# Attention output normalisation and residual add split into eight-head groups, with one query/key transpose moved within its slot

A Trainium2 kernel in raw Bass, reviewed for correctness before it was run.

## The reference

~~~python
import numpy as np
import jax
import jax.numpy as jnp
def _softmax(x, axis=-1):
    return jax.nn.softmax(x, axis=axis)
def _gelu(x):
    return jax.nn.gelu(x, approximate=True)
def _silu(x):
    return jax.nn.silu(x)
def _sigmoid(x):
    return jax.nn.sigmoid(x)
def _layernorm(x, axis=-1, eps=1e-05):
    m = jnp.mean(x, axis=axis, keepdims=True)
    v = jnp.var(x, axis=axis, keepdims=True)
    return (x - m) / jnp.sqrt(v + eps)
def _scatter_add(tgt, idx, src, axis=0):
    return tgt.at[idx].add(src)
def _segment_sum(src, seg, n):
    return jax.ops.segment_sum(src, seg, n)
kernel_name = 'mk_macaron_d2_jaxref_r8_3030d6'
def setup_inputs(seed: int=0):
    np.random.seed(seed)
    _w = jnp.asarray
    def _L0_attn_setup():
        import jax, jax.numpy as jnp
        import numpy as np
        EPS = 1e-08
        def _l2norm(v):
            return v / (jnp.linalg.norm(v, axis=-1, keepdims=True) + EPS)
        key = jax.random.key(seed)
        k1, k2, k3, k4 = jax.random.split(key, 4)
        B, T, C = (2, 256, 256)
        scale = 1.0 / np.sqrt(C)
        return {'x': jax.random.normal(k1, (B, T, C), dtype=jnp.float32), 'wq': jax.random.normal(k2, (C, C), dtype=jnp.float32) * scale, 'wk': jax.random.normal(k3, (C, C), dtype=jnp.float32) * scale, 'wv': jax.random.normal(k4, (C, C), dtype=jnp.float32) * scale, 'tau': jnp.ones((1,), dtype=jnp.float32), 'nu': jnp.ones((1,), dtype=jnp.float32)}
    _L0_attn_in = _L0_attn_setup()
    def _L0_ffn_setup():
        import jax, jax.numpy as jnp
        import numpy as np
        B, S, H = (4, 128, 256)
        E, K, I, SI = (16, 4, 176, 704)
        def _silu_mul(gu, inter):
            return jax.nn.silu(gu[:, :inter]) * gu[:, inter:]
        key = jax.random.key(seed)
        ks = jax.random.split(key, 7)
        s = 0.02
        return {'hidden_states': jax.random.normal(ks[0], (B, S, H), jnp.float32), 'gate_w': jax.random.normal(ks[1], (E, H), jnp.float32) * s, 'expert_gate_up': jax.random.normal(ks[2], (E, 2 * I, H), jnp.float32) * s, 'expert_down': jax.random.normal(ks[3], (E, H, I), jnp.float32) * s, 'shared_gate_up': jax.random.normal(ks[4], (2 * SI, H), jnp.float32) * s, 'shared_down': jax.random.normal(ks[5], (H, SI), jnp.float32) * s, 'shared_gate_vec': jax.random.normal(ks[6], (1, H), jnp.float32) * s}
    _L0_ffn_in = _L0_ffn_setup()
    def _L1_attn_setup():
        import jax, jax.numpy as jnp
        import numpy as np
        B_, L_, D_MODEL = (2, 512, 256)
        EXPAND, HEADDIM, DCONV = (2, 64, 4)
        INNER = EXPAND * D_MODEL
        NHEADS = INNER // HEADDIM
        key = jax.random.key(seed)
        ks = jax.random.split(key, 8)
        f32 = jnp.float32
        return {'hidden_states': jax.random.normal(ks[0], (B_, L_, D_MODEL), f32), 'in_proj_w': jax.random.normal(ks[1], (INNER, D_MODEL), f32) * 0.02, 'gate_proj_w': jax.random.normal(ks[2], (INNER, D_MODEL), f32) * 0.02, 'out_proj_w': jax.random.normal(ks[3], (D_MODEL, INNER), f32) * 0.02, 'conv_w': jax.random.normal(ks[4], (INNER, DCONV), f32) * 0.02, 'conv_b': jnp.zeros((INNER,), f32), 'dt_w': jax.random.normal(ks[5], (NHEADS, HEADDIM), f32) * 0.02, 'dt_b': jnp.zeros((NHEADS,), f32), 'A_log': jnp.zeros((NHEADS, HEADDIM), f32), 'Bp': jax.random.normal(ks[6], (NHEADS, HEADDIM), f32) * 0.02, 'Cp': jax.random.normal(ks[7], (NHEADS, HEADDIM), f32) * 0.02, 'Dp': jnp.ones((NHEADS, HEADDIM), f32)}
    _L1_attn_in = _L1_attn_setup()
    def _L1_ffn_setup():
        import jax, jax.numpy as jnp
        import numpy as np
        NUM_EXPERTS = 32
        TOP_K = 8
        THRESHOLD = 0.8
        HIDDEN = 256
        INTER = 96
        key = jax.random.key(seed)
        k1, k2, k3, k4 = jax.random.split(key, 4)
        hidden_states = jax.random.normal(k1, (2, 128, HIDDEN), jnp.float32)
        gate_weight = jax.random.normal(k2, (NUM_EXPERTS, HIDDEN), jnp.float32) * 0.02
        gate_up_proj = jax.random.normal(k3, (NUM_EXPERTS, 2 * INTER, HIDDEN), jnp.float32) * 0.02
        down_proj = jax.random.normal(k4, (NUM_EXPERTS, HIDDEN, INTER), jnp.float32) * 0.02
        return {'hidden_states': hidden_states, 'gate_weight': gate_weight, 'gate_up_proj': gate_up_proj, 'down_proj': down_proj}
    _L1_ffn_in = _L1_ffn_setup()
    _d = {'L0_attn_x': _L0_attn_in['x'], 'L0_attn_wq': _L0_attn_in['wq'], 'L0_attn_wk': _L0_attn_in['wk'], 'L0_attn_wv': _L0_attn_in['wv'], 'L0_attn_tau': _L0_attn_in['tau'], 'L0_attn_nu': _L0_attn_in['nu'], 'L0_ffn_gate_w': _L0_ffn_in['gate_w'], 'L0_ffn_expert_gate_up': _L0_ffn_in['expert_gate_up'], 'L0_ffn_expert_down': _L0_ffn_in['expert_down'], 'L0_ffn_shared_gate_up': _L0_ffn_in['shared_gate_up'], 'L0_ffn_shared_down': _L0_ffn_in['shared_down'], 'L0_ffn_shared_gate_vec': _L0_ffn_in['shared_gate_vec'], 'L1_attn_in_proj_w': _L1_attn_in['in_proj_w'], 'L1_attn_gate_proj_w': _L1_attn_in['gate_proj_w'], 'L1_attn_out_proj_w': _L1_attn_in['out_proj_w'], 'L1_attn_conv_w': _L1_attn_in['conv_w'], 'L1_attn_conv_b': _L1_attn_in['conv_b'], 'L1_attn_dt_w': _L1_attn_in['dt_w'], 'L1_attn_dt_b': _L1_attn_in['dt_b'], 'L1_attn_A_log': _L1_attn_in['A_log'], 'L1_attn_Bp': _L1_attn_in['Bp'], 'L1_attn_Cp': _L1_attn_in['Cp'], 'L1_attn_Dp': _L1_attn_in['Dp'], 'L1_ffn_gate_weight': _L1_ffn_in['gate_weight'], 'L1_ffn_gate_up_proj': _L1_ffn_in['gate_up_proj'], 'L1_ffn_down_proj': _L1_ffn_in['down_proj']}
    _x0 = _d['L0_attn_x']
    _d['L0_attn_x'] = jax.random.normal(jax.random.fold_in(jax.random.key(seed), 1), (4, 256, 256), dtype=_x0.dtype)
    del _x0
    return _d
def reference(L0_attn_x, L0_attn_wq, L0_attn_wk, L0_attn_wv, L0_attn_tau, L0_attn_nu, L0_ffn_gate_w, L0_ffn_expert_gate_up, L0_ffn_expert_down, L0_ffn_shared_gate_up, L0_ffn_shared_down, L0_ffn_shared_gate_vec, L1_attn_in_proj_w, L1_attn_gate_proj_w, L1_attn_out_proj_w, L1_attn_conv_w, L1_attn_conv_b, L1_attn_dt_w, L1_attn_dt_b, L1_attn_A_log, L1_attn_Bp, L1_attn_Cp, L1_attn_Dp, L1_ffn_gate_weight, L1_ffn_gate_up_proj, L1_ffn_down_proj):
    def _L0_attn_ref(x, wq, wk, wv, tau, nu):
        import jax, jax.numpy as jnp
        import numpy as np
        EPS = 1e-08
        def _l2norm(v):
            return v / (jnp.linalg.norm(v, axis=-1, keepdims=True) + EPS)
        B, T, C = x.shape
        H = 16
        D = C // H
        q = (x @ wq.T).reshape(B, T, H, D).transpose(0, 2, 1, 3)
        k = (x @ wk.T).reshape(B, T, H, D).transpose(0, 2, 1, 3)
        v = (x @ wv.T).reshape(B, T, H, D).transpose(0, 2, 1, 3)
        q, k, v = (_l2norm(q), _l2norm(k), _l2norm(v))
        scores = jnp.einsum('bhqd,bhkd->bhqk', q, k) * tau[0]
        causal = jnp.tril(jnp.ones((T, T), dtype=bool))
        scores = jnp.where(causal, scores, -jnp.inf)
        p = jax.nn.softmax(scores, axis=-1)
        out = jnp.einsum('bhqk,bhkd->bhqd', p, v)
        out = out.transpose(0, 2, 1, 3).reshape(B, T, C)
        return out * nu[0]
    def _L0_ffn_ref(hidden_states, gate_w, expert_gate_up, expert_down, shared_gate_up, shared_down, shared_gate_vec):
        import jax, jax.numpy as jnp
        import numpy as np
        B, S, H = (4, 128, 256)
        E, K, I, SI = (16, 4, 176, 704)
        def _silu_mul(gu, inter):
            return jax.nn.silu(gu[:, :inter]) * gu[:, inter:]
        orig_shape = hidden_states.shape
        x = hidden_states.reshape(-1, H)
        router_logits = x @ gate_w.T
        routing_probs = jax.nn.softmax(router_logits.astype(jnp.float32), axis=-1)
        topk_w, topk_idx = jax.lax.top_k(routing_probs, K)
        topk_w = topk_w / topk_w.sum(axis=-1, keepdims=True)
        topk_w = topk_w.astype(x.dtype)
        combine = (jax.nn.one_hot(topk_idx, E, dtype=x.dtype) * topk_w[..., None]).sum(1)
        shared = _silu_mul(x @ shared_gate_up.T, SI) @ shared_down.T
        shared = shared * jax.nn.sigmoid(x @ shared_gate_vec.T)
        def step(acc, ew):
            w_gu, w_d, cw = ew
            h = _silu_mul(x @ w_gu.T, I)
            return (acc + h @ w_d.T * cw[:, None], None)
        acc0 = jnp.zeros_like(x)
        sparse, _ = jax.lax.scan(step, acc0, (expert_gate_up, expert_down, combine.T))
        return (shared + sparse).reshape(orig_shape)
    def _L1_attn_ref(hidden_states, in_proj_w, gate_proj_w, out_proj_w, conv_w, conv_b, dt_w, dt_b, A_log, Bp, Cp, Dp):
        import jax, jax.numpy as jnp
        import numpy as np
        B_, L_, D_MODEL = (2, 512, 256)
        EXPAND, HEADDIM, DCONV = (2, 64, 4)
        INNER = EXPAND * D_MODEL
        NHEADS = INNER // HEADDIM
        B, L, _ = hidden_states.shape
        proj = hidden_states @ in_proj_w.T
        gate = jax.nn.sigmoid(hidden_states @ gate_proj_w.T)
        xp = jnp.pad(proj, ((0, 0), (DCONV - 1, 0), (0, 0)))
        conv = conv_b
        for k in range(DCONV):
            conv = conv + xp[:, k:k + L, :] * conv_w[:, k]
        conv = jax.nn.silu(conv)
        X = conv.reshape(B, L, NHEADS, HEADDIM)
        dt = jnp.einsum('blhp,hp->blh', X, dt_w) + dt_b
        dt = jax.nn.softplus(dt)
        A = -jnp.exp(A_log)
        decay = jnp.exp(dt[..., None] * A)
        drive = dt[..., None] * Bp * X
        def step(s, xs):
            d_t, b_t = xs
            s = d_t * s + b_t
            return (s, s)
        s0 = jnp.zeros((B, NHEADS, HEADDIM), X.dtype)
        _, states = jax.lax.scan(step, s0, (jnp.moveaxis(decay, 1, 0), jnp.moveaxis(drive, 1, 0)))
        states = jnp.moveaxis(states, 0, 1)
        y = Cp * states + Dp * X
        combined = y.reshape(B, L, INNER) * gate
        return combined @ out_proj_w.T
    def _L1_ffn_ref(hidden_states, gate_weight, gate_up_proj, down_proj):
        import jax, jax.numpy as jnp
        import numpy as np
        NUM_EXPERTS = 32
        TOP_K = 8
        THRESHOLD = 0.8
        HIDDEN = 256
        INTER = 96
        B, S, H = hidden_states.shape
        x = hidden_states.reshape(-1, H)
        logits = x @ gate_weight.T
        probs = jax.nn.softmax(logits.astype(jnp.float32), axis=-1).astype(logits.dtype)
        top_vals, top_idx = jax.lax.top_k(probs, TOP_K)
        renorm = top_vals / jnp.clip(jnp.sum(top_vals, axis=-1, keepdims=True), 1e-12)
        cum = jnp.cumsum(renorm, axis=-1)
        num_keep = jnp.minimum(jnp.sum((cum < THRESHOLD).astype(jnp.int32), axis=-1) + 1, TOP_K)
        active = jnp.arange(TOP_K)[None, :] < num_keep[:, None]
        rw = top_vals * active.astype(top_vals.dtype)
        rw = rw / jnp.clip(jnp.sum(rw, axis=-1, keepdims=True), 1e-12)
        combine = jnp.sum(jax.nn.one_hot(top_idx, NUM_EXPERTS, dtype=rw.dtype) * rw[..., None], axis=1)
        def body(acc, params):
            w_gu, w_d, ce = params
            gu = x @ w_gu.T
            g, u = jnp.split(gu, 2, axis=-1)
            h = jax.nn.silu(g) * u
            return (acc + h @ w_d.T * ce[:, None], None)
        out, _ = jax.lax.scan(body, jnp.zeros_like(x), (gate_up_proj, down_proj, combine.T))
        return out.reshape(B, S, H)
    x = L0_attn_x
    x = x + 0.5 * _L0_ffn_ref(_layernorm(x, axis=-1), L0_ffn_gate_w, L0_ffn_expert_gate_up, L0_ffn_expert_down, L0_ffn_shared_gate_up, L0_ffn_shared_down, L0_ffn_shared_gate_vec)
    x = x + _L0_attn_ref(_layernorm(x, axis=-1), L0_attn_wq, L0_attn_wk, L0_attn_wv, L0_attn_tau, L0_attn_nu)
    x = x + 0.5 * _L0_ffn_ref(_layernorm(x, axis=-1), L0_ffn_gate_w, L0_ffn_expert_gate_up, L0_ffn_expert_down, L0_ffn_shared_gate_up, L0_ffn_shared_down, L0_ffn_shared_gate_vec)
    x = x + 0.5 * _L1_ffn_ref(_layernorm(x, axis=-1), L1_ffn_gate_weight, L1_ffn_gate_up_proj, L1_ffn_down_proj)
    x = x + _L1_attn_ref(_layernorm(x, axis=-1), L1_attn_in_proj_w, L1_attn_gate_proj_w, L1_attn_out_proj_w, L1_attn_conv_w, L1_attn_conv_b, L1_attn_dt_w, L1_attn_dt_b, L1_attn_A_log, L1_attn_Bp, L1_attn_Cp, L1_attn_Dp)
    x = x + 0.5 * _L1_ffn_ref(_layernorm(x, axis=-1), L1_ffn_gate_weight, L1_ffn_gate_up_proj, L1_ffn_down_proj)
    return x
_drawn_inputs = setup_inputs
def setup_inputs(seed=0):
    import zlib
    import numpy as np
    out = dict(_drawn_inputs(seed))
    spreads = {'L1_attn_conv_b': (0.0, 0.626),
     'L1_attn_dt_b': (0.0, 2.0),
     'L1_attn_A_log': (0.0, 2.0),
     'L1_attn_Dp': (1.0, 0.6)}
    factors = {'L0_attn_wq': 18.686,
     'L0_attn_wk': 6.259,
     'L0_ffn_gate_w': 8.0,
     'L0_ffn_expert_gate_up': 7.877,
     'L0_ffn_expert_down': 7.87,
     'L0_ffn_shared_gate_up': 4.009,
     'L0_ffn_shared_down': 4.005,
     'L0_ffn_shared_gate_vec': 8.0,
     'L1_attn_in_proj_w': 8.0,
     'L1_attn_gate_proj_w': 8.0,
     'L1_attn_out_proj_w': 4.534,
     'L1_attn_conv_w': 8.0,
     'L1_attn_dt_w': 64.0,
     'L1_attn_Bp': 31.081,
     'L1_attn_Cp': 39.433,
     'L1_ffn_gate_weight': 8.0,
     'L1_ffn_gate_up_proj': 8.0,
     'L1_ffn_down_proj': 8.0}
    for name, (base, spread) in spreads.items():
        noise = np.random.default_rng([zlib.crc32(name.encode()), seed]).standard_normal(out[name].shape)
        drawn = base * np.exp(spread * noise) if base else spread * noise
        out[name] = jnp.asarray(drawn.astype(out[name].dtype))
    for name, factor in factors.items():
        out[name] = (out[name] * factor).astype(out[name].dtype)
    return out
~~~

## The kernel before

This version passed the check below.

Parts that the change does not touch are left out, as marked.

~~~python
from contextlib import ExitStack
import concourse.bass as bass
from concourse import mybir
F32 = mybir.dt.float32
F16 = mybir.dt.float16
I32 = mybir.dt.int32
ALU = mybir.AluOpType
ACT = mybir.ActivationFunctionType
AX = mybir.AxisListType
ds = bass.ds
P = 128
B, T, D = 4, 256, 256
TILES = B * T // P
KC = D // P
HALVES = 2
HT = TILES // HALVES
HN = HT * P
EPS = 1e-5
E0, K0, I0, SI0 = 16, 4, 176, 704
E1, K1, I1 = 32, 8, 96
KEEP = 0.8
EP = 32
PARTS = 3
NCH0 = -(-(E0 * I0 + SI0) // P)
NCH1 = E1 * I1 // P
CW = 2 * KC * P + D
HEADS, HD = 16, 16
INNER, TAPS, SHEADS = 512, 4, 8
CC = INNER // P
WCH0 = NCH0 + KC * 3 * D // CW
WCH1 = NCH1 + (KC * 2 * INNER + CC * D) // CW
SLOTS = 4
NV = TAPS + 5
W_SCALE = 256.0
C_SCALE = 4096.0
BIG = 3.0e38
FFN_STAGES = (0, 2, 3, 5)
ATTN_STAGE, SSM_STAGE = 1, 4
PASSES = len(FFN_STAGES) * HALVES
NCH = [NCH0] * 4 + [NCH1] * 4
BASE = [sum(NCH[:r]) for r in range(PASSES)]
LAG = 2
SEL_CUT = 12
PRE = -1
GAPS = {PRE: 6}
def make_plan():
    plan = {}
    lns = []
    def put(r, c, name, arg, pos="B"):
        n = NCH[r] if r >= 0 else GAPS[r]
        if c >= n:
            r, c = r + 1, c - n
        plan.setdefault((r, c), []).append((name, arg, pos))
    def ln(s, h, r, c):
        n = len(lns)
        lns.append((s, h))
        put(r, c, "ln_stats", n)
        put(r, c, "ln_pow", n)
        put(r, c + 1, "ln_xn", n)
        if n == 0:
            put(r, c + 1, "first_weights", 0)
        put(r, c + 2, "ln_turn", n, "A")
        put(r, c + 2, "ln_hi", n, "A")
        put(r, c + 2, "ln_lo", n)
        return c + 3
    def route(q, r, c):
        put(r, c, "logits", q, "A")
        put(r, c, "route_top", q)
        put(r, c, "route_exp", q)
        if q >= 4:
            c += 1
            put(r, c, "route_keep", q)
        put(r, c + 1, "route_weights", q)
        put(r, c + 2, "route_parts", q)
        put(r, c + 3, "c_turn", q, "A")
        put(r, c + 3, "c_copy", q, "A")
    def attn(h, r):
        def at(name, *slots):
            for t, (c, pos) in enumerate(slots):
                put(r, c, name, 4 * h + t, pos)
        at("qkv", (4, "A"), (4, "B"), (5, "A"), (5, "B"))
        at("qkv_copy", (4, "A"), (4, "B"), (5, "A"), (5, "B"))
        at("qkv_square", (4, "B"), (5, "A"), (5, "B"), (6, "A"))
        at("qkv_sum", (5, "A"), (5, "B"), (6, "A"), (6, "B"))
        for n, slots in enumerate(((5, 5, 6, 7), (8, 9, 10, 10))):
            for name, c in zip(("norm_start", "norm_step", "norm_step", "norm_end"), slots):
                put(r, c, name, 2 * h + n)
        at("q_lo", (8, "B"), (9, "B"), (11, "B"), (12, "B"))
        at("qkv_scale", (8, "A"), (8, "B"), (11, "A"), (11, "B"))
        at("qkv_hi", (8, "A"), (9, "A"), (11, "A"), (12, "A"))
        at("k_lo", (8, "B"), (9, "B"), (11, "B"), (12, "B"))
        at("qk_turn", (9, "A"), (10, "A"), (12, "A"), (13, "A"))
        at("q_copy", (9, "B"), (10, "A"), (12, "B"), (13, "A"))
        at("k_copy", (9, "B"), (10, "B"), (12, "B"), (13, "B"))
        for i in range(8):
            n = 16 * h + 2 * i
            c = 14 + i
            put(r, c, "scores", n, "A")
            put(r, c, "p_exp", n, "A")
            put(r, c, "p_lo", n)
            put(r, c, "scores", n + 1)
            put(r, c, "p_exp", n + 1)
            put(r, c + 1, "p_lo", n + 1, "A")
            put(r, c + 1, "pv", n)
            put(r, c + 1, "pv", n + 1)
            put(r, c + 1, "o_copy", n // 2)
            if i % 4 == 3:
                put(r, c + 1, "o_add", 2 * h + i // 4)
        return 22
    def ssm(h, r):
        for cc in range(CC):
            n = CC * h + cc
            put(r, 4 + cc, "proj", n)
            put(r, 5 + cc, "x_pad", n, "A")
            put(r, 5 + cc, "g_tanh", n, "A")
            put(r, 6 + cc, "x_tanh", n, "A")
            put(r, 6 + cc, "x_silu", n)
        for cc in range(CC):
            put(r, 5 + cc, "x_conv", CC * h + cc)
            put(r, 6 + cc, "z", CC * h + cc)
        put(r, 10, "sp_arg", h, "A")
        put(r, 10, "sp_exp", h, "A")
        put(r, 10, "sp_one", h)
        put(r, 11, "sp_ln", h, "A")
        put(r, 11, "sp_dt", h)
        put(r, 11, "x_skip", CC * h)
        for cc in range(CC):
            n = CC * h + cc
            put(r, 12 + cc, "dt_spread", n, "A")
            put(r, 12 + cc, "decay", n, "A")
            put(r, 12 + cc, "scan", n)
            put(r, 12 + cc, "y", n)
            if cc + 1 < CC:
                put(r, 12 + cc, "x_skip", n + 1)
            put(r, 13 + cc, "y_hi", n, "A")
            put(r, 13 + cc, "y_lo", n, "A")
            put(r, 13 + cc, "out_proj", n)
        put(r, 17, "ssm_add", h, "A")
        return 17
    route(0, PRE, ln(0, 0, PRE, 0))
    route(1, 0, ln(0, 1, 0, 4))
    for h, r in ((0, 1), (1, 2)):
        put(r, 1, "ffn_add", r - 1)
        ln(1, h, r, 1)
        c = attn(h, r)
        route(2 + h, r, ln(2, h, r, c))
    put(3, 1, "ffn_add", 2)
    route(4, 3, ln(3, 0, 3, 4))
    put(4, 1, "ffn_add", 3)
    route(5, 4, ln(3, 1, 4, 4))
    for h, r in ((0, 5), (1, 6)):
        put(r, 1, "ffn_add", r - 1)
        ln(4, h, r, 1)
        c = ssm(h, r)
        route(6 + h, r, ln(5, h, r, c))
    put(7, 1, "ffn_add", 6)
    return plan, lns
def build(nc, x_in, w0_in, w1_in, rw_in, sel0_in, sel1_in, const_in, tau_in, nu_in, vec_in,
          dtw_in, dtb_in, head_in, out):
    plan, lns = make_plan()
    ctx = ExitStack()
    with ctx:
        def sb(name, shape, dt=F32):
            return ctx.enter_context(nc.sbuf_tensor(name, shape, dt))
        def sem(name):
            return ctx.enter_context(nc.semaphore(name))
        x = sb("x", [P, TILES, D])
        whi = sb("whi", [P, WCH0 * CW], F16)
        wlo = sb("wlo", [P, WCH0 * CW], F16)
        stage = sb("stage", [P, SLOTS, CW])
        sel = sb("sel", [PARTS * EP, NCH0 * P], F16)
        xn = sb("xn", [P, HT, D])
        xhi = sb("xhi", [P, KC, HALVES * HN], F16)
# ... lines 174 to 210 left out
        SCR = 12384
        scr = sb("scr", [P, SCR])
        at = [0]
        def carve(n32):
            at[0] += n32
            assert at[0] <= SCR, at[0]
            return scr[:, at[0] - n32:at[0]]
        VW = 2 * (HD + 1)
        raw01 = carve(2 * 3 * D)
        osum = scr[:, 0:2 * HEADS * VW].rearrange("p (t h c) -> p t h c", t=2, c=VW)
        parts = carve(2 * 2 * HEADS * 64 // 2)
        q4 = parts[:, 0:1024].bitcast(F16).rearrange("p (t h s d) -> p t h s d", t=2, s=4, d=HD)
        k4 = parts[:, 1024:2048].bitcast(F16).rearrange("p (t h s d) -> p t h s d", t=2, s=4, d=HD)
        q4f = q4.rearrange("p t h s d -> p t (h s d)")
        k4f = k4.rearrange("p t h s d -> p t (h s d)")
        q4T = carve(2 * 8 * T // 2).bitcast(F16).rearrange("p (b r n) -> p b r n", b=2, n=T)
        k4T = carve(2 * 8 * T // 2).bitcast(F16).rearrange("p (b r n) -> p b r n", b=2, n=T)
        vaug = carve(4 * HEADS * VW // 2).bitcast(F16).rearrange("p (t h c) -> p t h c", t=4, c=VW)
        prob = carve(2 * 768)
        squares = prob[:, 0:768]
# ... lines 231 to 237 left out
        plo = [part4(k, 768) for k in range(4)]
        onum = carve(2 * HEADS * (HD + 1)).rearrange("p (t h c) -> p t h c", t=2, c=HD + 1)
        ss = sb("ss", [P, 2, 48])
        newton = sb("newton", [P, 3, 96])
        rnorm = sb("rnorm", [P, 2, 96])
        orec = sb("orec", [P, 2 * HEADS])
        tau = sb("tau", [P, 1])
        nu = sb("nu", [P, 1])
        ntau = sb("ntau", [P, 1])
        at[0] = 0
        vec = sb("vec", [P, CC, NV])
        dtw = sb("dtw", [P, CC, SHEADS])
# ... lines 250 to 256 left out
        sp = carve(8 * HN).rearrange("p (b n) -> p b n", b=8)
        at[0] -= 7 * HN
        decay = carve(HN)
        drive = carve(HN)
# ... lines 261 to 266 left out
        DT = 0
        ps = ctx.enter_context(nc.psum_tensor("ps", [P, 8, 512], F32))
        G_BANK, U_BANK, F_BANK, ACC = 0, 1, 2, 3
# ... lines 270 to 288 left out
        down_done = sem("down_done")
        x_added = [sem(f"x_added{h}") for h in range(HALVES)]
        qkv_ready, raw_done, sq_done, ss_done = sem("qkv_ready"), sem("raw_done"), sem("sq_done"), sem("ss_done")
        rnorm_done, scaled, qkv_his = sem("rnorm_done"), sem("scaled"), sem("qkv_his")
        k_los, q_los, qk_turned = sem("k_los"), sem("q_los"), sem("qk_turned")
        q_copied, k_copied = sem("q_copied"), sem("k_copied")
        s_ready, p_exped, p_his, p_los = sem("s_ready"), sem("p_exped"), sem("p_his"), sem("p_los")
        pv_done, o_copied, o_step = sem("pv_done"), sem("o_copied"), sem("o_step")
        proj_ready, g_ready, xpad_done, tap0_done = sem("proj_ready"), sem("g_ready"), sem("xpad_done"), sem("tap0_done")
        gtanh_done, conv_done, ctanh_done, xs_done = sem("gtanh_done"), sem("conv_done"), sem("ctanh_done"), sem("xs_done")
# ... lines 299 to 307 left out
        def ln_of(s, h):
            return lns.index((s, h)) + 1
        def run(chunk, piece, down=None):
            waiting = []
            for r in range(PRE, PASSES):
                n = NCH[r] if r >= 0 else 0
                c = 0
                while c < n + GAPS.get(r, 0) or (r == PASSES - 1 and waiting):
# ... lines 316 to 319 left out
                    if quiet > 1:
                        with chunk.eng.Fori(c // 4, c // 4 + quiet) as i:
                            for k in range(4):
                                chunk(r, i * 4 + k, k, lambda pos: None)
                                if down:
                                    down(r, i * 4 + (k - LAG), (k - LAG) % 4)
# ... lines 326 to 348 left out
        def _(sp_):
# ... lines 350 to 365 left out
            for g in range(NCH0, WCH0):
                sp_.wait_ge(w_split, g - SLOTS + 1)
                load(w0_in[g], g % SLOTS)
            for t, s in ((tau, tau_in), (nu, nu_in)):
                sp_.dma_start(t[:, :], s.partition_broadcast(P)).then_inc(small_loaded, 16)
            sp_.dma_start(vec[:, :, :], vec_in).then_inc(small_loaded, 16)
# ... lines 372 to 377 left out
            for k, (a, b) in enumerate(((0, SEL_CUT), (SEL_CUT, NCH1))):
                sp_.wait_ge(up_ready, BASE[3] + b)
                sp_.dma_start(sel[:, a * P:b * P], sel1_in[:, a * P:b * P]).then_inc(sel1_loaded[k], 16)
            sp_.wait_ge(x_added[1], added(ATTN_STAGE))
            sp_.dma_start(heads, head_in).then_inc(heads_loaded, 16)
            sp_.wait_ge(heads_loaded, 16)
            for h in range(HALVES):
                sp_.wait_ge(x_added[h], added(5))
                sp_.dma_start(ov[:, HT * h:HT * (h + 1), :], x[:, HT * h:HT * (h + 1), :]).then_inc(out_stored, 16)
            sp_.wait_ge(small_loaded, 16 * 5)
            sp_.wait_ge(out_stored, 32)
        SPLIT_AHEAD, SPLIT_BEHIND = 2, 3
# ... lines 390 to 403 left out
        def _(pool):
# ... lines 405 to 424 left out
            def piece(name, n):
                if name == "ln_pow":
                    pool.wait_ge(ln_var, HT * (n + 1))
                    pool.tensor_scalar(rstd[:, :], meanvar[:, :, 1], EPS, 1.0, ALU.add, ALU.mult)\
                        .then_inc(pool_step, 1)
                    pool.wait_ge(pool_step, n + 1)
# ... lines 431 to 436 left out
                elif name == "qkv_scale":
                    pool.wait_ge(rnorm_done, n // 2 + 1)
                    v = raw[n % 4].rearrange("p (h d) -> p h d", d=HD)
                    w = rnorm[:, n // 2 % 2, 48 * (n % 2):48 * (n % 2) + 48].unsqueeze(2).to_broadcast([P, 48, HD])
                    pool.tensor_tensor(v, v, w, ALU.mult).then_inc(scaled, 1)
                elif name == "q_lo":
                    pool.wait_ge(qkv_his, n + 1)
                    src = raw[n % 4][:, 0:D].rearrange("p (h d) -> p h d", d=HD)\
                        .unsqueeze(2).to_broadcast([P, HEADS, 2, HD])
                    pool.tensor_tensor(q4[:, n % 2, :, 2:4, :], src, q4[:, n % 2, :, 0:2, :], ALU.subtract)\
                        .then_inc(q_los, 1)
# ... lines 448 to 467 left out
        def _(act):
# ... lines 469 to 481 left out
            def piece(name, n):
# ... lines 483 to 501 left out
                elif name == "qkv_copy":
                    act.wait_ge(qkv_ready, n + 1)
                    if n >= 4:
                        act.wait_ge(x_added[0], added(ATTN_STAGE))
                    act.activation(raw[n % 4], flat[:, S0 * 512:S0 * 512 + 3 * D], ACT.Copy).then_inc(raw_done, 1)
                elif name == "qkv_hi":
# ... lines 508 to 510 left out
                    for m, dst in enumerate((q4[:, n % 2, :, 0:2, :], k4[:, n % 2, :, 0:3:2, :])):
                        src = raw[n % 4][:, m * D:(m + 1) * D].rearrange("p (h d) -> p h d", d=HD)\
                            .unsqueeze(2).to_broadcast([P, HEADS, 2, HD])
                        act.activation(dst, src, ACT.Copy)
                    act.activation(vaug[:, n % 4, :, 0:HD], raw[n % 4][:, 2 * D:3 * D].rearrange("p (h d) -> p h d", d=HD),
                                   ACT.Copy).then_inc(qkv_his, 1)
                elif name == "q_copy":
# ... lines 518 to 577 left out
        def _(pe):
# ... lines 579 to 608 left out
            def down(r, c, k):
                if isinstance(c, int) and c == 0:
                    if r:
                        pe.wait_ge(x_added[(r - 1) % 2], added(stage_of(r - 1)))
                    for b in range(2):
                        pe.matmul(ps[:, ACC + b, :], zero16[:, :], xhi[:, 0, 0:HN] if r % 2 == 0 else xhi[:, 0, HN:2 * HN],
# ... lines 615 to 623 left out
            def piece(name, n):
# ... lines 625 to 654 left out
                elif name == "qkv":
# ... lines 656 to 667 left out
                    mm.then_inc(qkv_ready, 1)
                elif name == "qk_turn":
                    pe.wait_ge(k_los, n + 1)
                    pe.wait_ge(q_los, n + 1)
# ... lines 672 to 680 left out
                elif name == "scores":
# ... lines 682 to 688 left out
                    for j in range(2):
                        rows = slice(64 * j, 64 * j + 64)
                        pe.matmul(ps[:, S0 + j, 0:T], k4T[rows, b, p, 0:P], q4T[rows, b, p, :], start=True, stop=False,
                                  skip_group_check=True)
# ... lines 693 to 699 left out
                elif name == "pv":
                    pe.wait_ge(p_los, n + 1)
                    if n % 2 == 0 and n:
                        pe.wait_ge(o_copied, n // 2)
                    b = n // 8 % 2
                    for j in range(2):
                        head = 2 * (n % 8) + j
                        for qb in range(2):
                            o = (qb * 4 + head % 4) * VW
                            terms = [(a, kb) for kb in range(qb + 1) for a in (phi, plo)]
                            for m, (a, kb) in enumerate(terms):
                                col = qb * P if kb == 0 else T
                                mm = pe.matmul(ps[:, S2, o:o + VW], a[n % 4][:, j, col:col + P],
                                               vaug[:, 2 * b + kb, head, :], start=(m == 0), stop=(m == len(terms) - 1))
                    mm.then_inc(pv_done, 1)
# ... lines 715 to 763 left out
        def _(dve):
            count = [0]
            def step(ins):
                count[0] += 1
                ins.then_inc(dve_step, 1)
                dve.wait_ge(dve_step, count[0])
            def bc(a, n):
                return a.unsqueeze(2).to_broadcast([P, HT, n])
            def split(r, j, g, quarter, k):
                if r == 0 or r == PRE:
                    i = quarter if isinstance(quarter, int) else None
                dve.wait_ge(stage_loaded[k], quarter * 4 + 16)
                if r in (3, 4):
                    dve.wait_ge(down_done, j + (BASE[3] + 1))
                dve.tensor_scalar(whi[:, ds(j * CW, CW)], stage[:, k, :], W_SCALE, None, ALU.mult).then_inc(w_scaled, 1)
                dve.tensor_scalar(stage[:, k, :], stage[:, k, :], W_SCALE, None, ALU.mult).then_inc(w_scaled, 1)
            def chunk(r, c, k, side):
                base = BASE[r]
# ... lines 782 to 786 left out
                dve.scalar_tensor_tensor(out=a, in0=gtanh[:, k % 2, :], scalar=1.0, in1=ps[:, G_BANK, :],
                                         op0=ALU.add, op1=ALU.mult).then_inc(act_done, 1)
                dve.wait_ge(act_done, c + (base + 1))
                dve.wait_ge(up_ready, c + (base + 1))
# ... lines 791 to 796 left out
            def add_to_x(bank, h, scale):
                for b in range(2):
                    xb = x[:, HT * h + 2 * b:HT * h + 2 * b + 2, :].rearrange("p t c -> p (t c)")
                    ins = dve.scalar_tensor_tensor(out=xb, in0=ps[:, bank + b, :], scalar=scale, in1=xb,
                                                   op0=ALU.mult, op1=ALU.add)
                ins.then_inc(x_added[h], 1)
            def ffn_add(r):
                dve.wait_ge(down_done, BASE[r] + NCH[r])
                add_to_x(ACC, r % 2, 0.5 / W_SCALE)
            def piece(name, n):
                if name == "ln_stats":
# ... lines 808 to 810 left out
                    else:
                        dve.wait_ge(x_added[h], added(s - 1))
                    for i in range(HT):
                        ins = dve.bn_stats(stats[:, i, :], x[:, HT * h + i, :])
                    step(ins)
                    for i in range(HT):
                        dve.bn_aggr(meanvar[:, i, :], stats[:, i, :]).then_inc(ln_var, 1)
# ... lines 818 to 826 left out
                elif name == "ln_lo":
                    h = lns[n][1]
                    dve.wait_ge(x_hi, n + 1)
                    half = slice(HN * h, HN * (h + 1))
                    dve.tensor_tensor(xlo[:, :, half], ps[:, S0:S0 + 2, :], xhi[:, :, half], ALU.subtract)\
                        .then_inc(x_lo, 1)
# ... lines 833 to 835 left out
                elif name == "route_top":
# ... lines 837 to 839 left out
                    step(dve.tensor_scalar(logits[:, :, :], ps[:, S2, 0:HT * EP].rearrange("p (t e) -> p t e", e=EP),
                                           1.0 / W_SCALE, None, ALU.mult))
                    for i in range(HT):
                        ins = dve.max(top8[:, i, :], logits[:, i, 0:e])
                    step(ins)
                    if n >= 4:
                        dve.tensor_tensor(below8[:, :, :], top8[:, :, :], top8[:, :, 0:1].to_broadcast([P, HT, 8]),
                                          ALU.subtract).then_inc(exp_in, 1)
                    dve.tensor_tensor(below[:, :, 0:e], logits[:, :, 0:e], top8[:, :, 0:1].to_broadcast([P, HT, e]),
                                      ALU.subtract).then_inc(exp_in, 1)
                    if n < 4:
                        dve.tensor_copy(to_replace[:, :, 0:K0], top8[:, :, 0:K0])
                        step(dve.memset(to_replace[:, :, K0:8], BIG))
                elif name == "route_keep":
                    dve.wait_ge(exp_out, 2 * n + 1)
                    step(dve.tensor_reduce(esum[:, :], exp8[:, :, :], AX.X, ALU.add))
                    step(dve.reciprocal(erec[:, :], esum[:, :]))
                    step(dve.tensor_tensor(exp8[:, :, :], exp8[:, :, :], bc(erec[:, :], 8), ALU.mult))
                    dve.memset(active[:, :, 0:1], 1.0)
                    for i in range(HT):
                        ins = dve.tensor_tensor_scan(cum8[:, i, :], ones8[:, :], exp8[:, i, :], 0.0, ALU.mult, ALU.add)
                    step(ins)
                    step(dve.tensor_scalar(active[:, :, 1:8], cum8[:, :, 0:7], KEEP, None, ALU.is_lt))
                    dve.tensor_scalar(inactive[:, :, :], active[:, :, :], -BIG, BIG, ALU.mult, ALU.add)
                    step(dve.tensor_tensor(to_replace[:, :, :], top8[:, :, :], active[:, :, :], ALU.mult))
                    step(dve.tensor_tensor(to_replace[:, :, :], to_replace[:, :, :], inactive[:, :, :], ALU.add))
                elif name == "route_weights":
                    e = E0 if n < 4 else E1
                    for i in range(HT):
                        ins = dve.match_replace(replaced[:, i, 0:e], to_replace[:, i, :], logits[:, i, 0:e], -BIG)
                    step(ins)
                    step(dve.tensor_tensor(picked[:, :, 0:e], replaced[:, :, 0:e], logits[:, :, 0:e], ALU.not_equal))
                    dve.wait_ge(exp_out, 2 * n + 2)
                    step(dve.tensor_tensor(picked[:, :, 0:e], picked[:, :, 0:e], expd[:, :, 0:e], ALU.mult))
                    step(dve.tensor_reduce(esum[:, :], picked[:, :, 0:e], AX.X, ALU.add))
                    step(dve.reciprocal(erec[:, :], esum[:, :]))
                    step(dve.tensor_scalar(erec[:, :], erec[:, :], C_SCALE, None, ALU.mult))
                    if n < 4:
                        dve.tensor_scalar(combine[:, :, E0:E0 + 1], sgate[:, :, :], C_SCALE / 2, C_SCALE / 2,
                                          ALU.mult, ALU.add)
                    step(dve.tensor_tensor(combine[:, :, 0:e], picked[:, :, 0:e], bc(erec[:, :], e), ALU.mult))
                elif name == "route_parts":
# ... lines 882 to 884 left out
                        part = cparts[:, :, k * EP:(k + 1) * EP]
                        dve.tensor_copy(part, combine[:, :, :]).then_inc(cparts_ready, 1)
                        dve.wait_ge(cparts_ready, 3 * n + k + 1)
                        if k < PARTS - 1:
                            step(dve.tensor_tensor(combine[:, :, :], combine[:, :, :], part, ALU.subtract))
                elif name == "ffn_add":
                    ffn_add(n)
                    if n == 0:
                        dve.wait_ge(small_loaded, 16 * 5)
                        dve.memset(vaug[:, :, :, HD:HD + 1], 1.0)
                        dve.memset(vaug[:, :, :, VW - 1:VW], 0.0)
                        dve.tensor_scalar(hide16[:, :], tri, 1.0, 60000.0, ALU.subtract, ALU.mult)
                        dve.scalar_tensor_tensor(out=ntau[:, :], in0=tau[:, :], scalar=-1.0, in1=tau[:, :],
                                                 op0=ALU.mult, op1=ALU.min).then_inc(dve_consts, 1)
                    if n == 4:
                        dve.wait_ge(act_consts, 2)
                        dve.tensor_scalar(nega[:, :], nega[:, :], -1.0, None, ALU.mult)
                        for b in range(2):
                            dve.memset(xpad[:, b, :, 0:3], 0.0)
                        dve.tensor_scalar(vec[:, :, TAPS + 4], vec[:, :, TAPS + 4], 0.5, None, ALU.mult)
                        dve.tensor_scalar(vec[:, :, TAPS + 2], vec[:, :, TAPS + 2], 0.5, None, ALU.mult)\
                            .then_inc(dve_consts, 1)
                elif name == "qkv_sum":
                    dve.wait_ge(sq_done, n + 1)
                    dve.tensor_reduce(ss[:, n % 2, :], squares.rearrange("p (h d) -> p h d", d=HD), AX.X, ALU.add)\
                        .then_inc(ss_done, 1)
                elif name in ("norm_start", "norm_step", "norm_end"):
                    y, a, m = [newton[:, k, :] for k in range(3)]
                    if name == "norm_start":
                        dve.wait_ge(ss_done, 2 * n + 2)
                        s = ss[:, :, :].rearrange("p t h -> p (t h)")
                        step(dve.tensor_scalar(a.bitcast(I32), s.bitcast(I32), 1, None, ALU.logical_shift_right))
                        step(dve.tensor_scalar(y.bitcast(I32), a.bitcast(I32), -1.0, float(0x5f3759df),
                                               ALU.mult, ALU.add))
                        step(dve.tensor_scalar(m, s, -0.5, None, ALU.mult))
                    if name != "norm_end":
                        step(dve.tensor_tensor(a, y, m, ALU.mult))
                        step(dve.tensor_tensor(a, a, y, ALU.mult))
                        step(dve.scalar_tensor_tensor(out=y, in0=a, scalar=1.5, in1=y, op0=ALU.add, op1=ALU.mult))
                    if name == "norm_end":
                        step(dve.scalar_tensor_tensor(out=a, in0=m, scalar=-2.0, in1=y, op0=ALU.mult, op1=ALU.mult))
                        step(dve.tensor_scalar(a, a, 1e-8 * W_SCALE, None, ALU.add))
                        r = rnorm[:, n % 2, :]
                        step(dve.reciprocal(r, a))
                        q = r.rearrange("p (t h) -> p t h", t=2)[:, :, 0:HEADS]
                        dve.tensor_scalar(q, q, tau[:, 0:1], None, ALU.mult).then_inc(rnorm_done, 1)
                elif name == "k_lo":
                    dve.wait_ge(qkv_his, n + 1)
                    src = raw[n % 4][:, D:2 * D].rearrange("p (h d) -> p h d", d=HD)\
                        .unsqueeze(2).to_broadcast([P, HEADS, 2, HD])
                    dve.tensor_tensor(k4[:, n % 2, :, 1:4:2, :], src, k4[:, n % 2, :, 0:3:2, :], ALU.subtract)
                    dve.tensor_tensor(vaug[:, n % 4, :, HD + 1:2 * HD + 1],
                                      raw[n % 4][:, 2 * D:3 * D].rearrange("p (h d) -> p h d", d=HD),
                                      vaug[:, n % 4, :, 0:HD], ALU.subtract).then_inc(k_los, 1)
                elif name == "k_copy":
                    dve.wait_ge(qk_turned, n + 1)
                    dve.tensor_copy(k4T[:, n // 2 % 2, :, P * (n % 2):P * (n % 2) + P],
                                    ps[:, S1, :].bitcast(F16).rearrange("p (r n) -> p r n", n=P)).then_inc(k_copied, 1)
                elif name == "o_copy":
                    dve.wait_ge(pv_done, 2 * n + 2)
                    g = n % 4
                    dve.tensor_copy(osum[:, :, 4 * g:4 * g + 4, :],
                                    ps[:, S2, 0:8 * VW].rearrange("p (t h c) -> p t h c", t=2, c=VW))\
                        .then_inc(o_copied, 1)
                elif name == "o_add":
                    dve.wait_ge(o_copied, 4 * n + 4)
                    o = onum
                    dve.tensor_tensor(o, osum[:, :, :, 0:HD + 1], osum[:, :, :, HD + 1:VW], ALU.add).then_inc(o_step, 1)
                    dve.wait_ge(o_step, 4 * n + 1)
                    rec = orec[:, :].rearrange("p (t h) -> p t h", t=2)
                    dve.reciprocal(rec, o[:, :, :, HD]).then_inc(o_step, 1)
                    dve.wait_ge(o_step, 4 * n + 2)
                    dve.tensor_scalar(orec[:, :], orec[:, :], nu[:, 0:1], None, ALU.mult).then_inc(o_step, 1)
                    dve.wait_ge(o_step, 4 * n + 3)
                    dve.tensor_tensor(o[:, :, :, 0:HD], o[:, :, :, 0:HD], rec.unsqueeze(3).to_broadcast([P, 2, HEADS, HD]),
                                      ALU.mult).then_inc(o_step, 1)
                    dve.wait_ge(o_step, 4 * n + 4)
                    xb = x[:, 2 * n:2 * n + 2, :].rearrange("p t (h d) -> p t h d", d=HD)
                    dve.tensor_tensor(xb, xb, o[:, :, :, 0:HD], ALU.add).then_inc(x_added[n // 2], 1)
                elif name == "x_conv":
                    dve.wait_ge(tap0_done, n + 1)
                    cv = conv[:, n % 2, :].rearrange("p (s n) -> p s n", s=2)
                    for k in range(1, TAPS):
                        if k > 1:
                            dve.wait_ge(conv_done, 3 * n + k - 1)
                        dve.scalar_tensor_tensor(out=cv, in0=xpad[:, n % 2, :, k:k + T], scalar=vec[:, n % CC, k:k + 1],
                                                 in1=cv, op0=ALU.mult, op1=ALU.add).then_inc(conv_done, 1)
                elif name == "x_silu":
                    dve.wait_ge(ctanh_done, n + 1)
                    dve.scalar_tensor_tensor(out=xs[:, n % CC, :], in0=ctanh, scalar=1.0, in1=conv[:, n % 2, :],
                                             op0=ALU.add, op1=ALU.mult).then_inc(xs_done, 1)
                elif name == "sp_arg":
                    z = sp[0:SHEADS, 1, :]
                    dve.wait_ge(z_ready, n + 1)
                    step(dve.tensor_scalar(z, ps[0:SHEADS, S2, :], 0.5, dtb[:, 0:1], ALU.mult, ALU.add))
                    dve.scalar_tensor_tensor(out=sp[0:SHEADS, 2, :], in0=z, scalar=-1.0, in1=z,
                                             op0=ALU.mult, op1=ALU.min).then_inc(nabs_done, 1)
                elif name == "sp_one":
                    e, w, t1, t2 = [sp[0:SHEADS, k, :] for k in (3, 4, 6, 7)]
                    dve.wait_ge(e_done, n + 1)
                    dve.tensor_scalar(w, e, 1.0, None, ALU.add).then_inc(one_done, 1)
                    dve.wait_ge(one_done, n + 1)
                    dve.tensor_scalar(t2, e, -0.5, 1.0, ALU.mult, ALU.add)
                    step(dve.scalar_tensor_tensor(out=t1, in0=w, scalar=1.0, in1=e, op0=ALU.subtract, op1=ALU.subtract))
                    step(dve.tensor_tensor(t1, t1, t2, ALU.mult))
                elif name == "sp_dt":
                    z, lw, t1 = [sp[0:SHEADS, k, :] for k in (1, 5, 6)]
                    dve.wait_ge(ln_done, n + 1)
                    step(dve.tensor_tensor(t1, lw, t1, ALU.subtract))
                    dve.scalar_tensor_tensor(out=sp[0:SHEADS, DT, :], in0=z, scalar=0.0, in1=t1,
                                             op0=ALU.max, op1=ALU.add).then_inc(dt_done, 1)
                elif name == "scan":
                    cc = n % CC
                    dve.wait_ge(dt_ready, n + 1)
                    dve.wait_ge(decay_done, n + 1)
                    dve.scalar_tensor_tensor(out=drive, in0=ps[:, S2, :], scalar=vec[:, cc, TAPS + 2:TAPS + 3],
                                             in1=xs[:, cc, :], op0=ALU.mult, op1=ALU.mult).then_inc(drive_done, 1)
                    dve.wait_ge(drive_done, n + 1)
                    for q in range(2):
                        ins = dve.tensor_tensor_scan(states[:, q * T:(q + 1) * T], decay[:, q * T:(q + 1) * T],
                                                     drive[:, q * T:(q + 1) * T], 0.0, ALU.mult, ALU.add)
                    ins.then_inc(scan_done, 1)
                elif name == "y":
                    cc = n % CC
                    dve.wait_ge(scan_done, n + 1)
                    dve.wait_ge(skip_done, n + 1)
                    dve.scalar_tensor_tensor(out=states, in0=states, scalar=vec[:, cc, TAPS + 3:TAPS + 4], in1=skip,
                                             op0=ALU.mult, op1=ALU.add).then_inc(y_done, 1)
                    dve.wait_ge(y_done, n + 1)
                    if n:
                        dve.wait_ge(clo_done, n)
                    dve.scalar_tensor_tensor(out=comb, in0=gt[:, cc, :], scalar=1.0, in1=states,
                                             op0=ALU.add, op1=ALU.mult).then_inc(comb_done, 1)
                elif name == "ssm_add":
                    dve.wait_ge(outp_done, CC * (n + 1))
                    add_to_x(S0, n, 0.5 / W_SCALE)
            chunk.eng = dve
            run(chunk, piece)
            ffn_add(PASSES - 1)
def lay_out(i):
    import numpy as np
    f = np.float32
    out = {"x_in": np.ascontiguousarray(i["L0_attn_x"]).reshape(B * T, D)}
    def chunks(gate, up, down, n):
# ... lines 1029 to 1065 left out
    for n, e in ((0, expert0), (1, expert1)):
        out[f"sel{n}_in"] = np.tile(e[None, :] == np.arange(EP)[:, None], (PARTS, 1)).astype(np.float16)
# ... lines 1068 to 1076 left out
    out["dtb_in"] = i["L1_attn_dt_b"].reshape(SHEADS, 1)
    out["head_in"] = (np.arange(SHEADS)[:, None] == np.arange(INNER)[None, :] // hd).astype(f).reshape(SHEADS, CC, P)
    return {k: np.ascontiguousarray(v) for k, v in out.items()}
_ORDER = ["x_in", "w0_in", "w1_in", "rw_in", "sel0_in", "sel1_in", "const_in", "tau_in", "nu_in", "vec_in",
          "dtw_in", "dtb_in", "head_in"]
def kernel(**inputs):
# ... lines 1083 to 1088 left out
    args = [nc.dram_tensor(n, arrays[n].shape, _mybir.dt.from_np(arrays[n].dtype), kind="ExternalInput").ap()
            for n in _ORDER]
    args.append(nc.dram_tensor("out", (B * T, D), _mybir.dt.float32, kind="ExternalOutput").ap())
# ... lines 1092 to 1095 left out
~~~

## The change

The attention epilogue used to wait until all 16 heads of a batch were in `osum`, then combined, normalised and added them to `x` in one burst on the Vector engine. The change runs that epilogue twice per batch, eight heads at a time, as soon as two `o_copy` pieces have landed, so the work spreads over more slots and less remains before the next layernorm. `x_added` still rises once per batch, on the second group. The third `qk_turn` of each half moves from position A to position B of slot 12, which gives its `q_lo` and `k_lo` producers in slot 11 more time.

~~~diff
--- before.py
+++ after.py
@@ -88,9 +88,9 @@
         at("q_lo", (8, "B"), (9, "B"), (11, "B"), (12, "B"))
         at("qkv_scale", (8, "A"), (8, "B"), (11, "A"), (11, "B"))
         at("qkv_hi", (8, "A"), (9, "A"), (11, "A"), (12, "A"))
         at("k_lo", (8, "B"), (9, "B"), (11, "B"), (12, "B"))
-        at("qk_turn", (9, "A"), (10, "A"), (12, "A"), (13, "A"))
+        at("qk_turn", (9, "A"), (10, "A"), (12, "B"), (13, "A"))
         at("q_copy", (9, "B"), (10, "A"), (12, "B"), (13, "A"))
         at("k_copy", (9, "B"), (10, "B"), (12, "B"), (13, "B"))
         for i in range(8):
             n = 16 * h + 2 * i
@@ -103,10 +103,10 @@
             put(r, c + 1, "p_lo", n + 1, "A")
             put(r, c + 1, "pv", n)
             put(r, c + 1, "pv", n + 1)
             put(r, c + 1, "o_copy", n // 2)
-            if i % 4 == 3:
-                put(r, c + 1, "o_add", 2 * h + i // 4)
+            if i % 2:
+                put(r, c + 1, "o_add", 4 * h + i // 2)
         return 22
     def ssm(h, r):
         for cc in range(CC):
             n = CC * h + cc
@@ -946,22 +946,27 @@
                     dve.tensor_copy(osum[:, :, 4 * g:4 * g + 4, :],
                                     ps[:, S2, 0:8 * VW].rearrange("p (t h c) -> p t h c", t=2, c=VW))\
                         .then_inc(o_copied, 1)
                 elif name == "o_add":
-                    dve.wait_ge(o_copied, 4 * n + 4)
-                    o = onum
-                    dve.tensor_tensor(o, osum[:, :, :, 0:HD + 1], osum[:, :, :, HD + 1:VW], ALU.add).then_inc(o_step, 1)
+                    dve.wait_ge(o_copied, 2 * n + 2)
+                    at_heads = slice(8 * (n % 2), 8 * (n % 2) + 8)
+                    o = onum[:, :, at_heads, :]
+                    rec = orec[:, :].rearrange("p (t h) -> p t h", t=2)[:, :, at_heads]
+                    dve.tensor_tensor(o, osum[:, :, at_heads, 0:HD + 1], osum[:, :, at_heads, HD + 1:VW], ALU.add)\
+                        .then_inc(o_step, 1)
                     dve.wait_ge(o_step, 4 * n + 1)
-                    rec = orec[:, :].rearrange("p (t h) -> p t h", t=2)
                     dve.reciprocal(rec, o[:, :, :, HD]).then_inc(o_step, 1)
                     dve.wait_ge(o_step, 4 * n + 2)
-                    dve.tensor_scalar(orec[:, :], orec[:, :], nu[:, 0:1], None, ALU.mult).then_inc(o_step, 1)
+                    dve.tensor_scalar(rec, rec, nu[:, 0:1], None, ALU.mult).then_inc(o_step, 1)
                     dve.wait_ge(o_step, 4 * n + 3)
-                    dve.tensor_tensor(o[:, :, :, 0:HD], o[:, :, :, 0:HD], rec.unsqueeze(3).to_broadcast([P, 2, HEADS, HD]),
+                    dve.tensor_tensor(o[:, :, :, 0:HD], o[:, :, :, 0:HD], rec.unsqueeze(3).to_broadcast([P, 2, 8, HD]),
                                       ALU.mult).then_inc(o_step, 1)
                     dve.wait_ge(o_step, 4 * n + 4)
-                    xb = x[:, 2 * n:2 * n + 2, :].rearrange("p t (h d) -> p t h d", d=HD)
-                    dve.tensor_tensor(xb, xb, o[:, :, :, 0:HD], ALU.add).then_inc(x_added[n // 2], 1)
+                    m = n // 2
+                    xb = x[:, 2 * m:2 * m + 2, P * (n % 2):P * (n % 2) + P].rearrange("p t (h d) -> p t h d", d=HD)
+                    ins = dve.tensor_tensor(xb, xb, o[:, :, :, 0:HD], ALU.add)
+                    if n % 2:
+                        ins.then_inc(x_added[n // 4], 1)
                 elif name == "x_conv":
                     dve.wait_ge(tap0_done, n + 1)
                     cv = conv[:, n % 2, :].rearrange("p (s n) -> p s n", s=2)
                     for k in range(1, TAPS):
~~~

## The check

The check is the build for the chip, then a run in the instruction-level simulator with its race detector on. The run must end, and the outputs must be finite and agree with the reference within bounds. The ways it can end:

A. it passes
B. a data race: two accesses to the same memory (SBUF, PSUM or DRAM) that nothing orders, a PSUM bank conflict among them
C. a semaphore race: a wait that different increments can meet, or an increment or clear that is not ordered with a wait and can change what the wait sees
D. deadlock or hang: instructions wait on each other for ever, whether the build finds the cycle, the simulator stops, or the run times out
E. NaN or inf turns up in an output or on the way
F. wrong values: finite, but they differ from the reference by more than the check allows
G. a read of memory that was never written or still holds another tile's data, or an access out of bounds
H. the build refuses the kernel: no space, an operand or instruction that the hardware rules do not allow, or a check of the builder such as low-precision accumulation
I. the chip stops the program with an error

## The review, before the run

**Indices of the new `o_add`.** Per half, `i` runs 0..7 and `o_copy` has index 8h+i, writing heads 4(i%4) to 4(i%4)+3. `o_add` is placed at odd `i` with n = 4h + i//2.
- i=1 gives n=0, heads 0..7, `wait_ge(o_copied, 2)`.
- i=3 gives n=1, heads 8..15, wait 4.
- i=5 gives n=2, heads 0..7 of the second batch, wait 6.
- For h=1, i=1 gives n=4 and wait 10, which matches copies 8 and 9.

Each wait names exactly the copies that fill `at_heads`. In `x`, m = n//2 picks tiles 2m and 2m+1. Columns `P*(n%2)` onward are 8·16 = 128 wide, so heads and columns agree.

**`o_step`.** Four increments per call and waits 4n+1 to 4n+4, with n = 0..7 in order. Every read-after-write inside the piece has its wait: `onum`, then `rec`, the scaled `rec`, the scaled `o`, and the add to `x`. The Trainium skill (VectorE: DVE Perf Modes) says same-engine read-after-write needs this, and none was dropped.

**`x_added`.** Before, it rose twice per half. Now only odd n increments: n=1 and 3 raise `x_added[0]`, n=5 and 7 raise `x_added[1]`. That is still two per half, so `added(ATTN_STAGE)` still holds for `ln_stats`, for `qkv_copy` with n >= 4 and for the SP load of `heads`. The even-n add to `x` carries no increment, but it precedes the odd one on the same engine. `add_to_x` already signals two writes with only the last one's increment.

**Reuse of `osum`, `onum`, `orec`.**
- `osum` lies over `raw01`. Its next foreign writer is `qkv_copy` n=4, behind `x_added[0]`. That increment follows the last `osum` read through the `o_step` waits.
- The next batch's `o_copy` rewrites `osum` on the same engine, after a waited `o_step`.
- `onum` heads 0..7 are rewritten two calls later on the same engine.
- `rec` now scales only the eight heads just written, so no unwritten or twice-scaled `orec` entry is touched.

**Operand shapes.** Slicing eight of 16 heads stops t and h from merging, so `o`, the `osum` slices and the broadcast `rec` have three free dimensions. The skill page on DVE scalar operands gives `tensor_tensor` three 3-D patterns. `k_lo` already passes a source with three unmergeable free dimensions (stride 0 in the middle). `rec` as [P,2,8] in `reciprocal` and `tensor_scalar` is legal.

**`qk_turn` for t=2 at (12, B).** It needs `k_los >= 3` and `q_los >= 3`, produced at (11, B). Its consumers `q_copy` and `k_copy` for t=2 sit at (12, B) on ACT and DVE and follow PE through `qk_turned`.
- On DVE, `k_lo` for t=3 comes first in that slot. It waits for `qkv_hi` t=3 at (12, A), which needs the Pool scale at (11, B); reuse of its buffer concerns transpose t=1, not t=2.
- PE at B feeding ACT or DVE at B of the same slot already occurs: `qkv` with `qkv_copy`, `scores` with `p_exp`, `pv` with `o_copy`. No cycle appears.
- `qk_turn` t=3 at (13, A) keeps its order on PE. No other PE piece of the attention plan uses the scratch banks between (12, A) and (12, B).

**Plan side effects.** Slots 16 and 20, which gain `o_add`, were already occupied, so no quiet stretch turned into a `Fori` loop changes. The last `o_add` lands at (22, B), ahead of `ln_stats`, which `ln(2, h, r, c)` appends afterwards.

**Numerics.** The arithmetic per head is unchanged; only the grouping differs.

**Least trust.** The omitted lines could hold another wait on `o_step`, whose count per batch doubled from 4 to 8. Every visible use is on DVE, and the visible cross-engine guard for this scratch is `x_added`. The hidden waits in `qk_turn` itself come next, though issuing it later relaxes its producers.

Chances: A 0.90, B 0.03, C 0.01, D 0.02, E 0.005, F 0.015, G 0.005, H 0.01, I 0.005.

Forecast: A.

## The result

The version passed the check.

## Which parts matter

Each of these was run through the same check:

- the change without its part at lines 92 to 92 (from `at("qk_turn", (9, "A"), (10, "A"), (12, "A"), (13, "A"))`) of the kernel before: passed the check
- the change without its part at lines 107 to 108 (from `if i % 4 == 3:`) of the kernel before: failed with a data race ("RaceCondition: Single-core race (core 0) / READ(scr) without proper synchronization with prior op WRITE(scr) which is DVE instruction #367, but this READ is only synchronized with DVE instructions through #365. / Prior Instruction I-10441 : DVE TensorCopy wait:S[pv_done]>=16 out=[dt.float32@scr_set+408:[[12384, 128], [544, 2], [1, 136]]] in=[dt.float32@ps_set+3584:[[4096, 128], [1, 272]]]  update:S[o_copied]++1")
- the change without its part at lines 950 to 963 (from `dve.wait_ge(o_copied, 4 * n + 4)`) of the kernel before: was refused by the build ("IndexError: slice (Some(8), Some(10), None) for dimension 1 is out of range [0, 8] for [128, 8, 256] /   line 1022, in _: run(chunk, piece) /   line 345, in run: side("B")")

## Why

The pass rests mainly on the plan and the `o_add` body changing together, and two of the runs with a part left out show this.

**Copies against waits.** The plan puts `o_copy` index 8h+i in slot 15+i. It puts `o_add` index n = 4h + i//2 in the same slot for odd i, after the copy. `dve.wait_ge(o_copied, 2 * n + 2)` therefore covers copies 0 to 2n+1, and copies 2n and 2n+1 fill exactly the eight heads of `at_heads`.

With the new body under the old plan, the run failed with a data race. There `o_add` n=1 stands at i=7 and waits for only 4 copies, yet it reads heads 8 to 15, which copies 6 and 7 have just rewritten. The message fits. `wait:S[pv_done]>=16` is 2·7+2, so the writer is copy 7, and its offset 408 is 12 heads of 34 values. Both instructions are on the Vector engine, so program order alone did not satisfy the detector.

**The slice of `x`.** With the new plan and the old body, the build refused the kernel. The old `x[:, 2 * n:2 * n + 2, :]` at n=4 asks for tiles 8 to 10 of 8, as the `IndexError` says. The new body uses `m = n // 2` and a 128-column window, so n=7 reaches tiles 6 and 7.

In that mix the old wait `4 * n + 4` would also have been unmeetable. In code order, `o_add` n=0 at slot 16 would wait for four copies while copies 2 and 3 come later, at slots 17 and 18, on the same engine. The refusal came first, so this hang was not run.

**`x_added`.** `if n % 2:` with `x_added[n // 4]` gives n=1 and 3 to half 0 and n=5 and 7 to half 1. That is two per half, as before. The even add carries no increment; the odd add's increment, later on the same engine, covers it. The race message counts synchronisation "through" a numbered Vector instruction, so a later one covers the earlier ones, and `add_to_x` relies on the same thing. An increment on every call would have raised the count by four per half and let later waits through early (not run).

**`orec`.** `dve.tensor_scalar(rec, rec, nu[:, 0:1], None, ALU.mult)` touches only the eight heads just inverted. The old `orec[:, :]` form would have read entries 8 to 15 of each tile before any write on the first call (not run).

**Reuse of `osum`.** Copy 4 overwrites heads 0 to 3 at slot 19. The last reader of the first batch is `o_add` n=1 at slot 18, and its `o_step` waits come first on the same engine. Copy 2 at slot 17 writes heads 8 to 11, away from the eight heads read at slot 16.

**The moved `qk_turn`.** Without this part the kernel also passed, so the move is not needed for correctness. At (12, B) the transpose still follows `k_lo` and `q_lo` for t=2 at (11, B). `q_copy` and `k_copy` for t=2 stand in the same slot; `k_copy` waits for the transpose through `qk_turned`.

The evidence does not settle whether either change makes the kernel faster. The body of `q_copy` and most of `qk_turn` are left out above, so their hidden waits are vouched for only by the pass.

## On a chip

No run on a chip is shown, and nothing above shows whether the regrouping saves time. The Trainium skill page on VectorE perf modes says that the drain between Vector instructions does not make a same-engine read-after-write safe on silicon; the visible `o_add` code places an `o_copied` or `o_step` wait before each read of `osum`, `onum` and `orec`.

## The review in hindsight

The forecast was right. The deciding step was the tally under "Indices of the new `o_add`": n=0 waits for 2 copies, n=1 for 4, n=4 for 10, and each matches the heads read. The run with the plan part left out failed on this pairing, which confirms that it carried the weight. The check "m = n//2 picks tiles 2m and 2m+1" met the other failing run, where the old slice ran out of range at n=4.

The `x_added` count, two per half before and after, was worked out with all four odd indices rather than assumed. The analysis of the moved `qk_turn` holds as far as the printed code shows; the run without that part passed too, so it guarded a choice that did not decide the result. The place of least trust, a hidden wait on `o_step`, was fairly marked as lying in omitted lines and caused no failure.

## What to carry to other kernels

When a step is split into smaller groups, recompute together the schedule index, the wait threshold, the data slice and the completion count; here, with only the body or only the schedule changed, the kernel raced or would not build. Check every threshold against the copies already issued at that point in the schedule, including those on the same engine, since the detector here did not accept Vector program order as a guard for a read after a write. If only the last group signals completion, count the signals per consumer and confirm that the earlier groups precede it on the same in-order compute engine; this does not carry over in general to DMAs, which need not complete in the order of issue.
